# A change to a kernel

A Trainium2 kernel in raw Bass. Each change is traced through the code before it is run; then its result is given, and at the end why.

## The inputs

The reference program's inputs, by name, type and shape:

~~~text
L0_attn_x: float32 [4, 1024, 256]
L0_attn_w_qkv: float32 [768, 256]
L0_attn_b_qkv: float32 [768]
L0_attn_w_out: float32 [256, 256]
L0_attn_b_out: float32 [256]
L0_ffn_topk_idx: int32 [2, 128, 4]
L0_ffn_topk_weight: float32 [2, 128, 4]
L0_ffn_gate_weight: float32 [16, 176, 256]
L0_ffn_up_weight: float32 [16, 176, 256]
L0_ffn_down_weight: float32 [16, 256, 176]
L1_attn_w_qkv: float32 [256, 768]
L1_attn_b_qkv: float32 [768]
L1_attn_w_proj: float32 [256, 256]
L1_attn_b_proj: float32 [256]
L1_ffn_weight: float32 [256, 256]
L1_ffn_bias: float32 [256]
~~~

## The kernel

This version passes the check below. Parts that the changes do not touch are left out, as marked.

~~~python
from contextlib import ExitStack
import numpy as np
import concourse.bass as bass
from concourse import mybir
F32 = mybir.dt.float32
BF16 = mybir.dt.bfloat16
I32 = mybir.dt.int32
ALU = mybir.AluOpType
ACT = mybir.ActivationFunctionType
AX_X = mybir.AxisListType.X
P = 128
B, S, D = 4, 1024, 256
NH, HD = 16, 16
DC = D // P
NT = B * S // P
TB = S // P
NG = 4
GH = NH // NG
VW = P // GH
C = 512
NE, FI, TOPK = 16, 176, 4
FC = FI // 2
MT_TILES = 2
EPS = 1e-5
MASKED = -1e30
OFFSET = 16.0
PARTS = 3
QK_ROWS = 6 * HD
POS_ROWS = 12
MAX_ROWS = PARTS
K_MAX = QK_ROWS + POS_ROWS
K_EXP = K_MAX + MAX_ROWS
Q_RUNS = [(0, 0, 3), (3, 0, 2), (5, 0, 1)]
K_RUNS = [(0, 0), (1, 0), (2, 0), (3, 1), (4, 1), (5, 2)]
LOADS = len(Q_RUNS) + len(K_RUNS) + 3
SLOTS = 4
LEAD = 11
# ... lines 38 to 44 stand in the diff
        for n in range(1, 5):
            per = 4 // n if n < 3 else 1
            for h in range(0, GH, per):
                units.append((cls, list(range(h, h + per)), 4 * cls + n - 1, cls * C, n * P))
    for qb in range(4, 8):
        for h in range(GH):
            units.append((2, [h], qb, 0, C))
    return units
# ... lines 53 to 60 stand in the diff
        units = [("M", g, i) for i in range(len(MAX_UNITS))]
        ahead += units[:3] + [("T", g - 1)] + units[3:] + [("F", g)]
    per_group = len(MAX_UNITS) + 2
    assert ORDER.count("M") == per_group
    def real(steps):
        return [s for s in steps if 0 <= s[1] < GROUPS]
    at = per_group + LEAD
    before, groups = real(ahead[:at]), []
    for g in range(GROUPS):
        own = {"E": iter([("E", g, n, h) for n in range(len(BLOCKS)) for h in range(GH)]),
               "V": iter([("V", g, n) for n in range(len(BLOCKS))]),
               "M": iter(ahead[at:at + per_group])}
        at += per_group
        steps = []
        for kind in ORDER:
            steps.append(next(own[kind]))
            if kind == "V" and BLOCKS[steps[-1][2]] in ((3, 0), (7, 1)):
                steps.append(("O", g, BLOCKS[steps[-1][2]][1]))
        assert all(next(i, None) is None for i in own.values())
        groups.append(real(steps))
    return before, groups
def relative(groups, it):
    return [(s[0], s[1] - NG * it, *s[2:]) for group in groups[NG * it:NG * (it + 1)] for s in group]
BEFORE, STEPS = attention_steps()
BODY = relative(STEPS, 0)
LAST = relative(STEPS, B - 1)
assert BODY == relative(STEPS, 1) == relative(STEPS, B - 2)
def banks(steps):
    return sum(s[0] in "MT" for s in steps)
def sandwich(nc, io, out):
    with ExitStack() as ctx:
        def sb(name, shape, dt=F32):
            return ctx.enter_context(nc.sbuf_tensor(name, shape, dt))
        in_use = []
        def sem(name):
            in_use.append(nc.alloc_semaphore(name))
            return in_use[-1]
        def stage_ends():
            nc.clear_and_free_semaphores(in_use)
            nc.all_engine_barrier()
            in_use.clear()
        q_dram = nc.dram_tensor("q_parts", [B, NG, PARTS, HD, GH, S], BF16).ap()
        k_dram = nc.dram_tensor("k_parts", [B, NG, PARTS, HD, GH, S], BF16).ap()
        v_dram = nc.dram_tensor("values", [B, NG, P, TB, P], F32).ap()
        o_dram = nc.dram_tensor("heads", [B, NG, P, S], F32).ap()
        i_dram = nc.dram_tensor("inverses", [B * NH, S], F32).ap()
        x = sb("x", [P, NT, D])
        w_qkv = sb("w_qkv", [P, 2, DC, 3 * D])
        b_qk = sb("b_qk", [P, 2, 4])
        b_v = sb("b_v", [P, 2, D])
        w_out = sb("w_out", [P, 2, DC, D])
        b_out = sb("b_out", [P, 2, D])
        ident = sb("ident", [P, P])
        ident_b = sb("ident_b", [P, P], BF16)
        mask_max = sb("mask_max", [P, P], BF16)
        eps = sb("eps", [P, 1])
        stats = sb("stats", [P, 2, 4, 6])
        moments = sb("moments", [P, 2, 4, 2])
        rstd = sb("rstd", [P, 2, 4])
        shift = sb("shift", [P, 2, 4])
        norm = sb("norm", [P, 2, 4, D])
        normT = sb("normT", [P, 2, DC * C])
# ... lines 123 to 154 stand in the diff
                q_dram=q_dram, k_dram=k_dram, v_dram=v_dram, o_dram=o_dram, pos_q=io["pos_q"], pos_k=io["pos_k"]))
            stage_ends()
            project_out(nc, sem, layer, dict(
                x=x, w_out=w_out, b_out=b_out, eps=eps, stats=stats, moments=moments, rstd=rstd, shift=shift, norm=norm, big=big, o_dram=o_dram, i_dram=i_dram))
            stage_ends()
            if layer == 0:
                experts(nc, sem, io, dict(
                    x=x, ident=ident, eps=eps, stats=stats, moments=moments, rstd=rstd, shift=shift, norm=norm, normT=normT,
                    big=big, ring=ring, accs=accs))
                stage_ends()
        linear(nc, sem, io, out, dict(
            x=x, ident=ident, eps=eps, stats=stats, moments=moments, rstd=rstd, shift=shift, norm=norm, normT=normT,
            big=big, ring=ring))
def project_qkv(nc, sem, layer, t):
    x, norm, normT = t["x"], t["norm"], t["normT"]
    stats, moments, rstd = t["stats"], t["moments"], t["rstd"]
    big, ring, accs = t["big"], t["ring"], t["accs"]
    scale = (0.25, 0.0625)[layer]
    n = f"p{layer}_"
    stats_done = sem(n + "stats_done")
    stats_seen = sem(n + "stats_seen")
    moments_done = sem(n + "moments_done")
    std_done = sem(n + "std_done")
    rstd_done = sem(n + "rstd_done")
    norm_done = sem(n + "norm_done")
    transposed = sem(n + "transposed")
    normT_done = sem(n + "normT_done")
    qk_made = sem(n + "qk_made")
    qk_left = sem(n + "qk_left")
    rest_done = sem(n + "rest_done")
    mid_done = sem(n + "mid_done")
    low_done = sem(n + "low_done")
    v_made = sem(n + "v_made")
    v_left = sem(n + "v_left")
# ... lines 189 to 194 stand in the diff
          nc.Block() as block):
# ... lines 196 to 201 stand in the diff
            sp.sem_inc(stored[1], FREE)
            with sp.Fori(0, B) as b:
                for u in range(2):
                    k = 2 * b + u
                    for m in range(4):
                        sp.wait_ge(low_done, FREE + 4 * k + m + 1)
                        dram = (t["q_dram"], t["k_dram"])[m // 2]
                        for g in range(2):
                            dst = dram[bass.ds(b, 1), 2 * (m % 2) + g, :, :, :, u * C:(u + 1) * C]
                            sp.dma_start(dst.rearrange("b part r j t -> (b r j) part t"),
                                         parts[64 * g:64 * g + 64, u, m]).then_inc(stored[u], 16)
                    sp.wait_ge(v_left, FREE + 4 * k + 4)
                    for g in range(NG):
                        dst = t["v_dram"][bass.ds(b, 1), g, :, 4 * u:4 * u + 4, :]
                        sp.dma_start(dst.rearrange("b p s c -> (b p) s c"),
# ... lines 217 to 328 stand in the diff
    with ExitStack() as ctx:
        def sb(name, shape, dt=F32):
            return ctx.enter_context(nc.sbuf_tensor(n + name, shape, dt))
        qT = sb("qT", [P, SLOTS, GH, S], BF16)
        kT = sb("kT", [P, SLOTS, GH, S], BF16)
        val = sb("val", [P, SLOTS, TB, P])
        prob = sb("prob", [P, PROBS, GH, C])
        tops = sb("tops", [P, SLOTS, 3, 4, GH])
        rest = sb("rest", [P, SLOTS, 2 * 4 * GH])
        topp = sb("topp", [P, SLOTS, PARTS, GH, 8], BF16)
        topT = sb("topT", [PARTS * GH * 8, SLOTS, P], BF16)
        heads = sb("heads", [P, 2, C])
        arrived = [sem(n + f"arrived{i}") for i in range(SLOTS)]
        toprows = [sem(n + f"toprows{i}") for i in range(SLOTS)]
        ring_made = sem(n + "ring_made")
        ring_free = sem(n + "ring_free")
        scores_made = sem(n + "scores_made")
        scores_free = sem(n + "scores_free")
        prob_used = sem(n + "prob_used")
        heads_left = sem(n + "heads_left")
        top_merged = sem(n + "top_merged")
        top_high = sem(n + "top_high")
        top_rest = sem(n + "top_rest")
        top_mid = sem(n + "top_mid")
        top_low = sem(n + "top_low")
        stored = [sem(n + f"stored{i}") for i in range(2)]
        def loop(eng, run):
            run(BEFORE, 0, 0)
            with eng.Fori(0, B - 1) as it:
                run(BODY, it, banks(BEFORE))
            run(LAST, B - 1, banks(BEFORE))
# ... lines 360 to 364 left out
        with nc.Block() as block:
            @block.sync
            def _(sp):
                def load(it, g):
                    s, more = where(g)
                    b = bass.ds(it + more, 1)
                    for block0, part, count in Q_RUNS:
                        sp.dma_start(qT[block0 * HD:(block0 + count) * HD, s],
                                     t["q_dram"][b, s, part:part + count].rearrange("b a r j t -> (b a r) j t"))\
                            .then_inc(arrived[s], 16)
                    for block0, part in K_RUNS:
                        sp.dma_start(kT[block0 * HD:(block0 + 1) * HD, s],
                                     t["k_dram"][b, s, part].rearrange("b r j t -> (b r) j t"))\
                            .then_inc(arrived[s], 16)
                    sp.dma_start(qT[QK_ROWS:K_MAX, s], t["pos_q"][layer, s]).then_inc(arrived[s], 16)
                    sp.dma_start(kT[QK_ROWS:K_EXP, s], t["pos_k"][layer, s]).then_inc(arrived[s], 16)
                    sp.dma_start(val[:, s], t["v_dram"][b, s].rearrange("b p k c -> (b p) k c"))\
                        .then_inc(arrived[s], 16)
                def run(steps, it, first):
                    r = 0
                    for step in steps:
                        g = step[1]
                        s, more = where(g)
# ... lines 388 to 396 left out
                        if step[0] == "O":
                            qc = step[2]
                            sp.wait_ge(heads_left, 2 + 2 * (NG * it + g) + qc + 1)
                            dst = t["o_dram"][bass.ds(it, 1), g, :, qc * C:(qc + 1) * C]
                            sp.dma_start(dst.rearrange("b r t -> (b r) t"), heads[:, qc, :])\
                                .then_inc(stored[qc], 16)
# ... lines 403 to 405 left out
                for i in range(SLOTS):
                    sp.sem_inc(toprows[i], FREE)
                for qc in range(2):
                    sp.sem_inc(stored[qc], FREE)
# ... lines 410 to 412 left out
                for qc in range(2):
                    sp.wait_ge(stored[qc], FREE + 16 * GROUPS)
            @block.tensor
            def _(pe):
                pe.sem_inc(prob_used, PROBS)
                def run(steps, it, first):
                    r = 0
                    for step in steps:
                        g = step[1]
                        s, more = where(g)
# ... lines 423 to 427 left out
                        if step[0] == "M":
                            cls, hs, qb, k0, keys = MAX_UNITS[step[2]]
                            if step[2] == 0:
                                pe.wait_ge(arrived[s], 16 * LOADS * (it + more + 1))
                            pe.wait_ge(ring_free, made + 1)
                            for i, h in enumerate(hs):
                                cols = ring[:, bank, i * keys:(i + 1) * keys]
                                last = nc.tensor.matmul(cols, qT[0:K_MAX, s, h, qb * P:(qb + 1) * P],
                                                        kT[0:K_MAX, s, h, k0:k0 + keys],
                                                        start=i == 0, stop=cls == 2, skip_group_check=True)
                                if cls < 2:
                                    last = nc.tensor.matmul(cols[:, keys - P:keys], t["ident_b"][:], t["mask_max"][:],
                                                            start=False, stop=True, skip_group_check=True)
                            last.then_inc(ring_made, 1)
                        if step[0] == "T":
                            pe.wait_ge(top_low, G + 1)
                            pe.wait_ge(ring_free, made + 1)
                            nc.tensor.transpose(ring[:, bank, 0:P // 2].bitcast(BF16)[0:PARTS * GH * 8, :],
                                                topp[:, s].rearrange("p a h q -> p (a h q)"), t["ident_b"][:])\
                                .then_inc(ring_made, 1)
                        if step[0] == "E":
# ... lines 449 to 452 left out
                            if n == 0 and h == 0:
                                pe.wait_ge(toprows[s], FREE + 16 * PARTS * (it + more + 1))
                            pe.wait_ge(scores_free, e + 1)
                            q0, q1 = max(kb * P, qc * C), (qc + 1) * C
                            last = nc.tensor.matmul(scores[:, slot, 0:q1 - q0],
# ... lines 458 to 460 left out
                            last.then_inc(scores_made, 1)
                        if step[0] == "V":
# ... lines 463 to 465 left out
                            if n in DIAGONAL:
                                pe.wait_ge(causal, TB * G + DIAGONAL.index(n) + 1)
# ... lines 468 to 471 left out
                            q0, q1 = max(kb * P, qc * C), (qc + 1) * C
                            for h in range(GH):
                                last = nc.tensor.matmul(accs[h * VW:(h + 1) * VW, qc, q0 - qc * C:C],
                                                        val[:, s, kb, h * VW:(h + 1) * VW],
# ... lines 476 to 478 left out
                            last.then_inc(prob_used, 1)
                loop(pe, run)
            @block.scalar
            def _(act):
                act.sem_inc(scores_free, DEPTH)
                act.sem_inc(heads_left, 2)
                def run(steps, it, _):
                    for step in steps:
                        G = NG * it + step[1]
                        if step[0] == "E":
# ... lines 489 to 492 left out
                            width = (qc + 1) * C - max(kb * P, qc * C)
# ... lines 494 to 498 left out
                        if step[0] == "O":
                            qc = step[2]
                            act.wait_ge(prob_used, PROBS + n_blocks * G + BLOCKS.index((4 * qc + 3, qc)) + 1)
                            act.wait_ge(stored[qc], FREE + 16 * G)
                            nc.scalar.copy(heads[:, qc, :], accs[:, qc, :]).then_inc(heads_left, 1)
                loop(act, run)
            @block.vector
            def _(dve):
                dve.sem_inc(ring_free, DEPTH)
                def run(steps, it, first):
                    r = 0
                    for step in steps:
                        g = step[1]
                        s, more = where(g)
# ... lines 513 to 518 left out
                        if step[0] == "M":
                            cls, hs, qb, _, keys = MAX_UNITS[step[2]]
                            nc.vector.reduce_max(
                                tops[:, s, cls, qb % 4, hs[0]:hs[-1] + 1],
                                ring[:, bank, 0:len(hs) * keys].rearrange("p (h k) -> p h k", k=keys),
                                axis=AX_X).then_inc(ring_free, 1)
                        if step[0] == "F":
# ... lines 526 to 533 left out
                            nc.vector.tensor_scalar(part(0), top, OFFSET, -1.0, ALU.add, ALU.mult)\
                                .then_inc(top_high, 1)
                            dve.wait_ge(top_high, G + 1)
                            nc.vector.scalar_tensor_tensor(left, top, OFFSET, part(0), ALU.add, ALU.add)\
                                .then_inc(top_rest, 1)
                            dve.wait_ge(top_rest, G + 1)
                            nc.vector.tensor_scalar(part(1), left, -1.0, None, ALU.mult).then_inc(top_mid, 1)
                            dve.wait_ge(top_mid, G + 1)
                            nc.vector.scalar_tensor_tensor(part(2), left, -1.0, part(1), ALU.mult, ALU.subtract)\
                                .then_inc(top_low, 1)
                        if step[0] == "T":
                            dve.wait_ge(toprows[s], FREE + 16 * PARTS * (it + more))
                            nc.vector.tensor_copy(topT[:, s, :],
                                                  ring[:, bank, 0:P // 2].bitcast(BF16)[0:PARTS * GH * 8, :])\
# ... lines 548 to 550 left out
            def _(pool):
                def run(steps, it, _):
                    for step in steps:
                        if step[0] == "E" and step[2] in DIAGONAL and step[3] == GH - 1:
                            G, n = NG * it + step[1], step[2]
                            pool.wait_ge(scores_free, DEPTH + GH * (n_blocks * G + n + 1))
                            pool.sem_inc(exps_seen, 1)
# ... lines 558 to 562 left out
def project_out(nc, sem, layer, t):
    x, y = t["x"], t["norm"]
    stats, moments, rstd, shift, big = t["stats"], t["moments"], t["rstd"], t["shift"], t["big"]
    n = f"o{layer}_"
# ... lines 567 to 570 left out
    scaled = sem(n + "scaled")
    y_made = sem(n + "y_made")
    y_left = sem(n + "y_left")
    stats_done = sem(n + "stats_done")
    stats_seen = sem(n + "stats_seen")
    moments_done = sem(n + "moments_done")
    std_done = sem(n + "std_done")
    rstd_done = sem(n + "rstd_done")
# ... lines 579 to 581 left out
    with (nc.sbuf_tensor(n + "heads_in", [P, 2, DC, C], F32) as heads_in,
          nc.sbuf_tensor(n + "inverse", [P, 2, DC, C], F32) as inverse,
          nc.sbuf_tensor(n + "denominators", [P, C], F32) as den, nc.Block() as block):
        rows = t["o_dram"].rearrange("b g (j r) t -> (b g j) r t", r=VW)
        halves = t["i_dram"].rearrange("h (u t) -> (h u) t", u=2)
        @block.sync
        def _(sp):
            sp.dma_start(den[:], rows[:, HD, :].rearrange("h (u t) -> h u t", u=2)).then_inc(den_loaded, 16)
# ... lines 590 to 592 left out
            with sp.Fori(0, B) as b:
                for u in range(2):
                    sp.wait_ge(y_made, FREE + 4 * b)
                    for c in range(DC):
                        heads = bass.ds(NH * b + c * NH // 2, NH // 2)
                        sp.dma_start(heads_in[:, u, c], rows[heads, 0:HD, u * C:(u + 1) * C])\
                            .then_inc(arrived[u], 16)
                        src = t["i_dram"][heads, u * C:(u + 1) * C].rearrange("h (o t) -> h o t", o=1)
                        sp.dma_start(inverse[:, u, c], src.to_broadcast([NH // 2, HD, C])).then_inc(arrived[u], 16)
        @block.gpsimd
        def _(pool):
            with pool.Fori(0, B) as b:
                for u in range(2):
                    pool.wait_ge(arrived[u], 16 * 2 * DC * (b + 1))
                    nc.gpsimd.tensor_tensor(heads_in[:, u], heads_in[:, u], inverse[:, u], ALU.mult)\
                        .then_inc(scaled, 1)
        @block.tensor
        def _(pe):
            pe.sem_inc(y_made, FREE)
            with pe.Fori(0, B) as b:
                for u in range(2):
                    pe.wait_ge(scaled, 2 * b + u + 1)
                    pe.wait_ge(y_left, FREE + 4 * b)
                    for s in range(4):
                        for c in range(DC):
                            last = nc.tensor.matmul(big[:, u, s * D:(s + 1) * D],
                                                    heads_in[:, u, c, s * P:(s + 1) * P], t["w_out"][:, layer, c, :],
                                                    start=c == 0, stop=c == DC - 1)
                        if s % 2:
                            last.then_inc(y_made, 1)
        @block.vector
        def _(dve):
            dve.sem_inc(y_left, FREE)
            dve.sem_inc(x_done, FREE)
            dve.wait_ge(den_loaded, 16)
            nc.vector.reciprocal(den[:], den[:]).then_inc(den_inverted, 1)
            with dve.Fori(0, B) as b:
                for u in range(2):
                    k = 2 * b + u
                    for half in range(2):
# ... lines 633 to 635 left out
                        nc.vector.tensor_tensor(
                            y[:, u, 2 * half:2 * half + 2, :],
                            big[:, u, half * C:(half + 1) * C].rearrange("p (s d) -> p s d", d=D),
                            t["b_out"][:, layer:layer + 1, :].to_broadcast([P, 2, D]), ALU.add).then_inc(y_left, 1)
                    dve.wait_ge(y_left, FREE + 2 * k + 2)
                    for s in range(4):
                        nc.vector.bn_stats(stats[:, u, s, :], y[:, u, s, :]).then_inc(stats_done, 1)
                    dve.wait_ge(stats_done, 4 * k + 4)
                    dve.sem_inc(stats_seen, 1)
                    for s in range(4):
                        nc.vector.bn_aggr(moments[:, u, s, :], stats[:, u, s, :]).then_inc(moments_done, 1)
                for u in range(2):
                    k = 2 * b + u
                    dve.wait_ge(std_done, k + 1)
                    nc.vector.reciprocal(rstd[:, u, :], rstd[:, u, :]).then_inc(rstd_done, 1)
                    dve.wait_ge(rstd_done, k + 1)
                    nc.vector.scalar_tensor_tensor(shift[:, u, :], moments[:, u, :, 0], -1.0, rstd[:, u, :],
                                                   ALU.mult, ALU.mult).then_inc(shift_done, 1)
                for u in range(2):
                    k = 2 * b + u
                    for s in range(4):
                        dve.wait_ge(y_done, 4 * k + s + 1)
                        here = x[:, bass.ds(8 * b + 4 * u + s, 1), :]
                        nc.vector.tensor_tensor(here, here, y[:, u, s:s + 1, :], ALU.add).then_inc(x_done, 1)
        @block.scalar
        def _(act):
            with act.Fori(0, B) as b:
                for u in range(2):
                    act.wait_ge(moments_done, 4 * (2 * b + u) + 4)
                    nc.scalar.activation(rstd[:, u, :], moments[:, u, :, 1], ACT.Sqrt, bias=t["eps"][:, 0:1])\
                        .then_inc(std_done, 1)
                for u in range(2):
                    k = 2 * b + u
                    act.wait_ge(shift_done, k + 1)
                    for s in range(4):
                        nc.scalar.activation(y[:, u, s, :], y[:, u, s, :], ACT.Identity,
                                             bias=shift[:, u, s:s + 1], scale=rstd[:, u, s:s + 1])\
                            .then_inc(y_done, 1)
def experts(nc, sem, io, t):
    x, norm, normT, big, ring, accs = t["x"], t["norm"], t["normT"], t["big"], t["ring"], t["accs"]
    stats, moments, rstd, shift = t["stats"], t["moments"], t["rstd"], t["shift"]
    nt = MT_TILES
    with ExitStack() as ctx:
        def sb(name, shape, dt=F32):
            return ctx.enter_context(nc.sbuf_tensor("e_" + name, shape, dt))
        w_in = sb("w_in", [P, 2, DC, 2 * FI])
# ... lines 682 to 695 left out
        moments_done = sem("e_moments_done")
        std_done = sem("e_std_done")
        share_done = sem("e_share_done")
        norm_done = sem("e_norm_done")
        transposed = sem("e_transposed")
        normT_done = sem("e_normT_done")
# ... lines 702 to 709 left out
        with nc.Block() as block:
            @block.sync
            def _(sp):
                sp.dma_start(idx[:], io["topk_idx"].rearrange("(n p) k -> p n k", p=P)).then_inc(routing, 16)
                sp.dma_start(chosen_w[:], io["topk_weight"].rearrange("(n p) k -> p n k", p=P)).then_inc(routing, 16)
                sp.dma_start(expert_no[:], io["expert_no"]).then_inc(routing, 16)
# ... lines 716 to 724 left out
            def _(dve):
                dve.sem_inc(act_done, FREE)
                dve.sem_inc(actT_done, FREE)
# ... lines 728 to 735 left out
                dve.sem_inc(moments_done, 1)
                dve.wait_ge(std_done, 1)
                link(nc.vector.reciprocal(rstd[:, 0, 0:nt], rstd[:, 0, 0:nt]))
                for s in range(nt):
                    nc.vector.tensor_scalar(norm[:, 0, s, :], x[:, s, :], moments[:, 0, s, 0:1], rstd[:, 0, s:s + 1],
                                            ALU.subtract, ALU.mult).then_inc(norm_done, 1)
# ... lines 742 to 752 left out
                dve.sem_inc(share_done, 1)
                dve.wait_ge(transposed, 1)
                nc.vector.tensor_copy(normT[:, 0, 0:DC * nt * P], big[:, 0, 0:DC * nt * P]).then_inc(normT_done, 1)
                with dve.Fori(0, NE // 2) as i:
                    for e in range(2):
                        dve.wait_ge(gate_done, nt * (2 * i + e) + nt)
                        dve.wait_ge(act_transposed, FREE + 2 * i)
                        for s in range(nt):
                            nc.vector.scalar_tensor_tensor(
                                act_in[:, e, s, :], gated[:, e, s, :], share[:, s, 0, bass.ds(2 * i + e, 1)],
                                big[:, e, s * C + FI:s * C + 2 * FI], ALU.mult, ALU.mult).then_inc(act_done, 1)
                    for e in range(2):
                        dve.wait_ge(act_transposed, FREE + 2 * i + e + 1)
                        dve.wait_ge(down_done, FREE + 2 * i)
                        nc.vector.tensor_copy(act_inT[:, e].rearrange("p c t -> p (c t)"),
                                              ring[0:FC, e, :]).then_inc(actT_done, 1)
# ... lines 769 to 773 left out
                dve.sem_inc(moments_done, 1)
                dve.wait_ge(std_done, 2)
# ... lines 776 to 781 left out
            def _(act):
                def root(n):
                    act.wait_ge(moments_done, n)
                    nc.scalar.activation(rstd[:, 0, 0:nt], moments[:, 0, 0:nt, 1], ACT.Sqrt, bias=t["eps"][:, 0:1])\
                        .then_inc(std_done, 1)
# ... lines 787 to 796 left out
            def _(pe):
                pe.sem_inc(down_done, FREE)
                pe.sem_inc(act_transposed, FREE)
                pe.wait_ge(norm_done, nt)
                for s in range(nt):
                    for c in range(DC):
                        last = nc.tensor.transpose(big[:, 0, (c * nt + s) * P:(c * nt + s + 1) * P],
                                                   norm[:, 0, s, c * P:(c + 1) * P], t["ident"][:])
                last.then_inc(transposed, 1)
                pe.wait_ge(normT_done, 1)
# ... lines 807 to 809 left out
                with pe.Fori(0, NE // 2) as i:
                    for e in range(2):
                        pe.wait_ge(w_arrived[e], 32 * (i + 1))
                        pe.wait_ge(act_done, FREE + nt * 2 * i)
                        for s in range(nt):
                            for c in range(DC):
                                last = nc.tensor.matmul(big[:, e, s * C:s * C + 2 * FI],
                                                        normT[:, 0, (c * nt + s) * P:(c * nt + s + 1) * P],
                                                        w_in[:, e, c, :], start=c == 0, stop=c == DC - 1)
                            last.then_inc(in_made, 1)
                    for e in range(2):
                        pe.wait_ge(act_done, FREE + nt * (2 * i + e) + nt)
                        pe.wait_ge(actT_done, FREE + 2 * i)
                        for c in range(2):
                            for s in range(nt):
                                last = nc.tensor.transpose(ring[0:FC, e, (c * nt + s) * P:(c * nt + s + 1) * P],
                                                           act_in[:, e, s, c * FC:(c + 1) * FC], t["ident"][:])
                        last.then_inc(act_transposed, 1)
                    for e in range(2):
                        pe.wait_ge(actT_done, FREE + 2 * i + e + 1)
                        for s in range(nt):
                            for c in range(2):
                                last = nc.tensor.matmul(accs[:, 0, s * D:(s + 1) * D],
                                                        act_inT[:, e, c, s * P:(s + 1) * P], w_down[:, e, c, :],
                                                        start=False, stop=True, skip_group_check=True)
                        last.then_inc(down_done, 1)
def linear(nc, sem, io, out, t):
    x, norm, normT, big, ring = t["x"], t["norm"], t["normT"], t["big"], t["ring"]
    stats, moments, rstd, shift = t["stats"], t["moments"], t["rstd"], t["shift"]
    with ExitStack() as ctx:
# ... lines 840 to 846 left out
        bias = sb("bias", [P, 1, D])
# ... lines 848 to 851 left out
        loaded = sem("l_loaded")
# ... lines 853 to 857 left out
        stats_done = sem("l_stats_done")
        stats_seen = sem("l_stats_seen")
        moments_done = sem("l_moments_done")
        std_done = sem("l_std_done")
        rstd_done = sem("l_rstd_done")
        norm_done = sem("l_norm_done")
        transposed = sem("l_transposed")
        normT_done = sem("l_normT_done")
# ... lines 866 to 876 left out
        with nc.Block() as block:
            @block.sync
            def _(sp):
                sp.dma_start(w[:], io["w_ffn"].rearrange("(c p) i -> p c i", p=P)).then_inc(loaded, 16)
                sp.dma_start(bias[:, 0, :], io["b_ffn"]).then_inc(loaded, 16)
                with sp.Fori(0, B) as b:
                    for u in range(2):
                        sp.wait_ge(x_done, FREE + 8 * b + 4 * u + 4)
                        dst = out[bass.ds(b, 1), u * C:(u + 1) * C, :]
                        sp.dma_start(dst.rearrange("b (s p) d -> p (b s) d", p=P),
                                     x[:, bass.ds(8 * b + 4 * u, 4), :]).then_inc(written, 16)
                sp.wait_ge(written, 16 * 2 * B)
            @block.scalar
            def _(act):
                act.wait_ge(loaded, 32)
# ... lines 892 to 894 left out
                with act.Fori(0, B) as b:
                    for u in range(2):
                        act.wait_ge(moments_done, 4 * (2 * b + u) + 4)
                        nc.scalar.activation(rstd[:, u, :], moments[:, u, :, 1], ACT.Sqrt, bias=t["eps"][:, 0:1])\
                            .then_inc(std_done, 1)
                    for u in range(2):
                        act.wait_ge(transposed, FREE + 2 * b + u + 1)
                        act.wait_ge(y_made, FREE + 4 * b)
                        nc.scalar.copy(normT[:, u, :], big[:, u, :]).then_inc(normT_done, 1)
# ... lines 904 to 907 left out
                    for u in range(2):
                        k = 2 * b + u
                        act.wait_ge(shift_done, k + 1)
                        for s in range(4):
                            nc.scalar.activation(y[:, u, s, :], y[:, u, s, :], ACT.Identity,
                                                 bias=shift[:, u, s:s + 1], scale=rstdy[:, u, s:s + 1])\
                                .then_inc(y_done, 1)
            @block.vector
            def _(dve):
                dve.sem_inc(norm_done, FREE)
                dve.sem_inc(y_left, FREE)
                dve.sem_inc(x_done, FREE)
# ... lines 920 to 987 left out
            def _(pe):
# ... lines 989 to 991 left out
                for co in range(DC):
                    for ci in range(DC):
                        last = nc.tensor.transpose(ring[:, 0, ci * D + co * P:ci * D + (co + 1) * P],
# ... lines 995 to 997 left out
                with pe.Fori(0, B) as b:
                    for u in range(2):
# ... lines 1000 to 1002 left out
                        for s in range(4):
                            for c in range(DC):
                                last = nc.tensor.transpose(big[:, u, c * C + s * P:c * C + (s + 1) * P],
                                                           norm[:, u, s, c * P:(c + 1) * P], t["ident"][:])
                        last.then_inc(transposed, 1)
                    for u in range(2):
                        k = 2 * b + u
                        pe.wait_ge(normT_done, k + 1)
                        for s in range(4):
                            for c in range(DC):
                                last = nc.tensor.matmul(big[:, u, s * D:(s + 1) * D],
# ... lines 1014 to 1049 left out
def layouts(a):
    order = np.arange(2 * D).reshape(4, 2, GH, HD).transpose(0, 1, 3, 2).reshape(-1)
    order = np.concatenate([order, np.arange(2 * D, 3 * D)])
    w_qkv = np.stack([a["L0_attn_w_qkv"].T, a["L1_attn_w_qkv"]])[:, :, order]
    b_qkv = np.stack([a["L0_attn_b_qkv"], a["L1_attn_b_qkv"]])
    w_out = np.stack([a["L0_attn_w_out"].T, a["L1_attn_w_proj"]])
# ... lines 1056 to 1077 left out
    io = {name: nc.dram_tensor(f"in_{name}", v.shape, mybir.dt.from_np(v.dtype), kind="ExternalInput").ap()
          for name, v in arrays.items()}
# ... lines 1080 to 1083 left out
~~~

## The check

Each version is built for the chip and then run in the instruction-level simulator with its race detector on. The run must end, and the outputs must be finite and agree with the reference within bounds. A version can fail by a data race, a semaphore race, a deadlock, NaN or inf, wrong values, a read of memory that it has not written, or a refusal by the build. The simulator fills memory that was never written with NaN and refuses most reads of bytes that still belong to an earlier tile.

## Change 1, to the kernel above

~~~diff
--- before.py
+++ after.py
@@ -38,7 +38,7 @@
 GROUPS = B * NG
 DEPTH = 3
 PROBS = 4
-FREE = 1
+FREE = 3
 def maximum_units():
     units = []
     for cls in (0, 1):
@@ -53,8 +53,8 @@
 MAX_UNITS = maximum_units()
 BLOCKS = [(kb, qc) for kb in range(TB) for qc in range(kb * P // C, S // C)]
 DIAGONAL = [BLOCKS.index((kb, kb * P // C)) for kb in range(TB)]
-ORDER = ("EEEMMEEMEMEEMEMEVEEEMMEEMEMEMEMEEMVEEEMMEMVEEEMMEMVEEEMMEMV"
-         "EEEMMEMVEEEMMEMMVEEEMMEMVEEEMVEMMMVMMVMMV")
+ORDER = ("EEEMMEEMEMEEMEVEEEMMEMEEMEMEMEMVEEEMMEEMEMVEEMEMEMVEEEMMEMVE"
+         "EEMMEMVEEEMMEMMVEEMEMEMVEEEVEMMVMMMVMVMM")
 def attention_steps():
     ahead = []
     for g in range(GROUPS + 2):
@@ -123,32 +123,28 @@
         psum = ctx.enter_context(nc.psum_tensor("psum", [P, 8, C], F32))
         big = psum[:, 0:4, :].rearrange("p (u h) c -> p u (h c)", u=2)
         ring, accs = psum[:, 4:6, :], psum[:, 6:8, :]
-        loaded = sem("loaded")
-        scaled = sem("scaled")
+        loaded, weights_loaded, rest_loaded, eps_set = (sem(name) for name in (
+            "loaded", "weights_loaded", "rest_loaded", "eps_set"))
+        small = [(ident[:], io["ident"]), (b_qk[:], io["b_qk"]), (b_v[:], io["b_v"])]
+        later = [(w_qkv[:, 1], io["w_qkv"][:, 1]), (w_out[:], io["w_out"]), (b_out[:], io["b_out"]), (ident_b[:], io["ident_b"]),
+                 (mask_max[:], io["mask_max"])]
         with nc.Block() as block:
-            loads = [(x[:], io["x"].rearrange("(t p) d -> p t d", p=P)),
-                     (w_qkv[:], io["w_qkv"]), (b_qk[:], io["b_qk"]), (b_v[:], io["b_v"]),
-                     (w_out[:], io["w_out"]), (b_out[:], io["b_out"]),
-                     (ident[:], io["ident"]), (ident_b[:], io["ident_b"]),
-                     (mask_max[:], io["mask_max"])]
             @block.sync
             def _(sp):
-                for dst, src in loads:
+                for dst, src in small:
                     sp.dma_start(dst, src).then_inc(loaded, 16)
-                sp.wait_ge(loaded, 16 * len(loads))
+                sp.dma_start(w_qkv[:, 0], io["w_qkv"][:, 0]).then_inc(weights_loaded, 16)
+                for dst, src in later:
+                    sp.dma_start(dst, src).then_inc(rest_loaded, 16)
             @block.vector
             def _(dve):
-                nc.vector.memset(eps[:], EPS).then_inc(scaled, 1)
-                dve.wait_ge(loaded, 16 * len(loads))
-                for layer in range(2):
-                    nc.vector.tensor_scalar(b_qk[:, layer, 0:2], b_qk[:, layer, 0:2], (0.25, 0.0625)[layer], None,
-                                            ALU.mult).then_inc(scaled, 1)
-        stage_ends()
+                nc.vector.memset(eps[:], EPS).then_inc(eps_set, 1)
         for layer in range(2):
             project_qkv(nc, sem, layer, dict(
                 x=x, w_qkv=w_qkv, b_qk=b_qk, b_v=b_v, ident=ident, eps=eps, stats=stats, moments=moments, rstd=rstd,
                 norm=norm, normT=normT, big=big, ring=ring, accs=accs,
-                q_dram=q_dram, k_dram=k_dram, v_dram=v_dram))
+                q_dram=q_dram, k_dram=k_dram, v_dram=v_dram, x_dram=io["x"], loaded=loaded, loads=len(small),
+                weights_loaded=weights_loaded, rest_loaded=rest_loaded, rest_loads=len(later), eps_set=eps_set))
             stage_ends()
             attend(nc, sem, layer, dict(
                 ident_b=ident_b, mask_max=mask_max, psum=psum,
@@ -189,6 +185,9 @@
     stored = [sem(n + f"stored{u}") for u in range(2)]
     ones_set = sem(n + "ones_set")
     stores = 4 * 2 + NG
+    if layer == 0:
+        x_arrived = sem(n + "x_arrived")
+        bias_scaled = sem(n + "bias_scaled")
     with (nc.sbuf_tensor(n + "qk32", [P, 4, C], F32) as qk32,
           nc.sbuf_tensor(n + "parts", [P, 2, 4, PARTS, C], BF16) as parts,
           nc.sbuf_tensor(n + "values", [P, 2, 4, NG, P], F32) as values,
@@ -196,6 +195,12 @@
         @block.gpsimd
         def _(pool):
             nc.gpsimd.memset(values[:], 1.0).then_inc(ones_set, 1)
+            if layer == 0:
+                with pool.Fori(0, B) as b:
+                    pool.dma_start(x[:, bass.ds(TB * b, TB), :],
+                                   t["x_dram"][bass.ds(S * b, S), :].rearrange("(t p) d -> p t d", p=P))\
+                        .then_inc(x_arrived, 16)
+                    pool.wait_ge(x_arrived, 16 * (b + 1))
         @block.sync
         def _(sp):
             sp.sem_inc(stored[0], FREE)
@@ -217,112 +222,166 @@
                                      values[:, u, :, g, :]).then_inc(stored[u], 16)
             for u in range(2):
                 sp.wait_ge(stored[u], FREE + 16 * stores * B)
+            if layer == 0:
+                sp.wait_ge(t["rest_loaded"], 16 * t["rest_loads"])
         @block.vector
         def _(dve):
             dve.sem_inc(norm_done, FREE)
             dve.sem_inc(low_done, FREE)
             dve.sem_inc(v_left, FREE)
+            def statistics(b, u):
+                k = 2 * b + u
+                if layer == 0:
+                    dve.wait_ge(x_arrived, 16 * (b + 1))
+                dve.wait_ge(norm_done, FREE + 8 * b)
+                for s in range(4):
+                    nc.vector.bn_stats(stats[:, u, s, :], x[:, bass.ds(8 * b + 4 * u + s, 1), :])\
+                        .then_inc(stats_done, 1)
+                dve.wait_ge(stats_done, 4 * k + 4)
+                dve.sem_inc(stats_seen, 1)
+                for s in range(4):
+                    nc.vector.bn_aggr(moments[:, u, s, :], stats[:, u, s, :]).then_inc(moments_done, 1)
+            def normalise(b, u):
+                k = 2 * b + u
+                dve.wait_ge(std_done, k + 1)
+                nc.vector.reciprocal(rstd[:, u, :], rstd[:, u, :]).then_inc(rstd_done, 1)
+                dve.wait_ge(rstd_done, k + 1)
+                dve.wait_ge(transposed, FREE + 2 * b)
+                for s in range(4):
+                    nc.vector.tensor_scalar(norm[:, u, s:s + 1, :], x[:, bass.ds(8 * b + 4 * u + s, 1), :],
+                                            moments[:, u, s, 0:1], rstd[:, u, s:s + 1],
+                                            ALU.subtract, ALU.mult).then_inc(norm_done, 1)
+            def split(b, u, m):
+                k = 2 * b + u
+                dve.wait_ge(qk_left, FREE + 2 * (4 * k + m) + 2)
+                nc.vector.tensor_tensor(qk32[:, m, :], qk32[:, m, :], parts[:, u, m, 0, :], ALU.subtract)\
+                    .then_inc(rest_done, 1)
+                dve.wait_ge(rest_done, 4 * k + m + 1)
+                nc.vector.tensor_copy(parts[:, u, m, 1, :], qk32[:, m, :]).then_inc(mid_done, 1)
+                dve.wait_ge(mid_done, 4 * k + m + 1)
+                nc.vector.tensor_tensor(parts[:, u, m, 2, :], qk32[:, m, :], parts[:, u, m, 1, :],
+                                        ALU.subtract).then_inc(low_done, 1)
+            def value(b, u, s):
+                dve.wait_ge(v_made, FREE + 2 * (2 * b + u) + s // 2 + 1)
+                if s == 0:
+                    dve.wait_ge(stored[u], FREE + 16 * stores * b)
+                dst = values[:, u, s].rearrange("p g (j c) -> p (g j) c", c=VW)[:, :, 0:HD]
+                nc.vector.tensor_tensor(
+                    dst, accs[:, s // 2, s % 2 * D:s % 2 * D + D].rearrange("p (h d) -> p h d", d=HD),
+                    t["b_v"][:, layer, :].rearrange("p (h d) -> p h d", d=HD), ALU.add).then_inc(v_left, 1)
+            def chunk(b, u, more):
+                if more:
+                    statistics(b + 1, u)
+                split(b, u, 0)
+                if more:
+                    normalise(b + 1, u)
+                for m in range(1, 4):
+                    split(b, u, m)
+                for s in range(4):
+                    value(b, u, s)
+            for u in range(2):
+                statistics(0, u)
+            for u in range(2):
+                normalise(0, u)
             dve.wait_ge(ones_set, 1)
-            with dve.Fori(0, B) as b:
+            if layer == 0:
+                dve.wait_ge(t["loaded"], 16 * t["loads"])
+                for other in range(2):
+                    nc.vector.tensor_scalar(t["b_qk"][:, other, 0:2], t["b_qk"][:, other, 0:2], (0.25, 0.0625)[other],
+                                            None, ALU.mult).then_inc(bias_scaled, 1)
+            with dve.Fori(0, B - 1) as b:
                 for u in range(2):
-                    k = 2 * b + u
-                    dve.wait_ge(norm_done, FREE + 8 * b)
-                    for s in range(4):
-                        nc.vector.bn_stats(stats[:, u, s, :], x[:, bass.ds(8 * b + 4 * u + s, 1), :])\
-                            .then_inc(stats_done, 1)
-                    dve.wait_ge(stats_done, 4 * k + 4)
-                    dve.sem_inc(stats_seen, 1)
-                    for s in range(4):
-                        nc.vector.bn_aggr(moments[:, u, s, :], stats[:, u, s, :]).then_inc(moments_done, 1)
-                for u in range(2):
-                    k = 2 * b + u
-                    dve.wait_ge(std_done, k + 1)
-                    nc.vector.reciprocal(rstd[:, u, :], rstd[:, u, :]).then_inc(rstd_done, 1)
-                    dve.wait_ge(rstd_done, k + 1)
-                    dve.wait_ge(transposed, FREE + 2 * b)
-                    for s in range(4):
-                        nc.vector.tensor_scalar(norm[:, u, s:s + 1, :], x[:, bass.ds(8 * b + 4 * u + s, 1), :],
-                                                moments[:, u, s, 0:1], rstd[:, u, s:s + 1],
-                                                ALU.subtract, ALU.mult).then_inc(norm_done, 1)
-                for u in range(2):
-                    k = 2 * b + u
-                    for m in range(4):
-                        dve.wait_ge(qk_left, FREE + 2 * (4 * k + m) + 2)
-                        nc.vector.tensor_tensor(qk32[:, m, :], qk32[:, m, :], parts[:, u, m, 0, :], ALU.subtract)\
-                            .then_inc(rest_done, 1)
-                        dve.wait_ge(rest_done, 4 * k + m + 1)
-                        nc.vector.tensor_copy(parts[:, u, m, 1, :], qk32[:, m, :]).then_inc(mid_done, 1)
-                        dve.wait_ge(mid_done, 4 * k + m + 1)
-                        nc.vector.tensor_tensor(parts[:, u, m, 2, :], qk32[:, m, :], parts[:, u, m, 1, :],
-                                                ALU.subtract).then_inc(low_done, 1)
-                    for s in range(4):
-                        dve.wait_ge(v_made, FREE + 2 * k + s // 2 + 1)
-                        if s == 0:
-                            dve.wait_ge(stored[u], FREE + 16 * stores * b)
-                        dst = values[:, u, s].rearrange("p g (j c) -> p (g j) c", c=VW)[:, :, 0:HD]
-                        nc.vector.tensor_tensor(
-                            dst, accs[:, s // 2, s % 2 * D:s % 2 * D + D].rearrange("p (h d) -> p h d", d=HD),
-                            t["b_v"][:, layer, :].rearrange("p (h d) -> p h d", d=HD), ALU.add).then_inc(v_left, 1)
+                    chunk(b, u, True)
+            for u in range(2):
+                chunk(B - 1, u, False)
         @block.scalar
         def _(act):
             act.sem_inc(normT_done, FREE)
             act.sem_inc(qk_left, FREE)
-            with act.Fori(0, B) as b:
+            def root(b, u):
+                act.wait_ge(moments_done, 4 * (2 * b + u) + 4)
+                nc.scalar.activation(rstd[:, u, :], moments[:, u, :, 1], ACT.Sqrt, bias=t["eps"][:, 0:1])\
+                    .then_inc(std_done, 1)
+            def copy(b, u):
+                act.wait_ge(transposed, FREE + 2 * b + u + 1)
+                act.wait_ge(v_made, FREE + 2 * (2 * b + u - 1))
+                nc.scalar.copy(normT[:, u, :], big[:, u, :]).then_inc(normT_done, 1)
+            def evacuate(b, u, m):
+                k = 2 * b + u
+                act.wait_ge(qk_made, 4 * k + m + 1)
+                act.wait_ge(low_done, FREE + 4 * k)
+                for dst in (qk32[:, m, :], parts[:, u, m, 0, :]):
+                    nc.scalar.activation(dst, ring[:, m % 2, :], ACT.Identity, bias=t["b_qk"][:, layer, m:m + 1],
+                                         scale=scale if m < 2 else 1.0).then_inc(qk_left, 1)
+            def chunk(b, u, more):
+                act.wait_ge(stored[u], FREE + 16 * stores * b)
+                evacuate(b, u, 0)
+                if more:
+                    root(b + 1, u)
+                for m in range(1, 4):
+                    evacuate(b, u, m)
+                if more:
+                    copy(b + 1, u)
+            if layer == 0:
+                act.wait_ge(t["eps_set"], 1)
+            for u in range(2):
+                root(0, u)
+            for u in range(2):
+                copy(0, u)
+            if layer == 0:
+                act.wait_ge(bias_scaled, 2)
+            with act.Fori(0, B - 1) as b:
                 for u in range(2):
-                    act.wait_ge(moments_done, 4 * (2 * b + u) + 4)
-                    nc.scalar.activation(rstd[:, u, :], moments[:, u, :, 1], ACT.Sqrt, bias=t["eps"][:, 0:1])\
-                        .then_inc(std_done, 1)
-                for u in range(2):
-                    act.wait_ge(transposed, FREE + 2 * b + u + 1)
-                    act.wait_ge(v_made, FREE + 4 * b)
-                    nc.scalar.copy(normT[:, u, :], big[:, u, :]).then_inc(normT_done, 1)
-                for u in range(2):
-                    k = 2 * b + u
-                    act.wait_ge(stored[u], FREE + 16 * stores * b)
-                    for m in range(4):
-                        act.wait_ge(qk_made, 4 * k + m + 1)
-                        act.wait_ge(low_done, FREE + 4 * k)
-                        for dst in (qk32[:, m, :], parts[:, u, m, 0, :]):
-                            nc.scalar.activation(dst, ring[:, m % 2, :], ACT.Identity,
-                                                 bias=t["b_qk"][:, layer, m:m + 1],
-                                                 scale=scale if m < 2 else 1.0).then_inc(qk_left, 1)
+                    chunk(b, u, True)
+            for u in range(2):
+                chunk(B - 1, u, False)
         @block.tensor
         def _(pe):
             pe.sem_inc(transposed, FREE)
             pe.sem_inc(v_made, FREE)
-            with pe.Fori(0, B) as b:
+            def transpose(b, u):
+                pe.wait_ge(norm_done, FREE + 4 * (2 * b + u) + 4)
+                pe.wait_ge(normT_done, FREE + 2 * b)
+                for s in range(4):
+                    for c in range(DC):
+                        last = nc.tensor.transpose(big[:, u, c * C + s * P:c * C + (s + 1) * P],
+                                                   norm[:, u, s, c * P:(c + 1) * P], t["ident"][:])
+                last.then_inc(transposed, 1)
+            def products(b, u):
+                k = 2 * b + u
+                pe.wait_ge(normT_done, FREE + k + 1)
+                for m in range(4):
+                    if u or m >= 2:
+                        pe.wait_ge(qk_left, FREE + 2 * (4 * k + m - 1))
+                    else:
+                        pe.wait_ge(qk_left, FREE + 16 * b)
+                    for c in range(DC):
+                        last = nc.tensor.matmul(ring[:, m % 2, :],
+                                                t["w_qkv"][:, layer, c, m * P:(m + 1) * P],
+                                                normT[:, u, c * C:(c + 1) * C], start=c == 0, stop=c == DC - 1)
+                    last.then_inc(qk_made, 1)
+                for s in range(4):
+                    if s % 2 == 0:
+                        pe.wait_ge(v_left, FREE + 4 * k)
+                    for c in range(DC):
+                        last = nc.tensor.matmul(accs[:, s // 2, s % 2 * D:s % 2 * D + D],
+                                                normT[:, u, c * C + s * P:c * C + (s + 1) * P],
+                                                t["w_qkv"][:, layer, c, 2 * D:3 * D],
+                                                start=c == 0, stop=c == DC - 1)
+                    if s % 2:
+                        last.then_inc(v_made, 1)
+            if layer == 0:
+                pe.wait_ge(t["loaded"], 16 * t["loads"])
+            for u in range(2):
+                transpose(0, u)
+            if layer == 0:
+                pe.wait_ge(t["weights_loaded"], 16)
+            with pe.Fori(0, B - 1) as b:
                 for u in range(2):
-                    k = 2 * b + u
-                    pe.wait_ge(norm_done, FREE + 4 * k + 4)
-                    pe.wait_ge(normT_done, FREE + 2 * b)
-                    for s in range(4):
-                        for c in range(DC):
-                            last = nc.tensor.transpose(big[:, u, c * C + s * P:c * C + (s + 1) * P],
-                                                       norm[:, u, s, c * P:(c + 1) * P], t["ident"][:])
-                    last.then_inc(transposed, 1)
-                for u in range(2):
-                    k = 2 * b + u
-                    pe.wait_ge(normT_done, FREE + k + 1)
-                    for m in range(4):
-                        if u or m >= 2:
-                            pe.wait_ge(qk_left, FREE + 2 * (4 * k + m - 1))
-                        else:
-                            pe.wait_ge(qk_left, FREE + 16 * b)
-                        for c in range(DC):
-                            last = nc.tensor.matmul(ring[:, m % 2, :],
-                                                    t["w_qkv"][:, layer, c, m * P:(m + 1) * P],
-                                                    normT[:, u, c * C:(c + 1) * C], start=c == 0, stop=c == DC - 1)
-                        last.then_inc(qk_made, 1)
-                    for s in range(4):
-                        if s % 2 == 0:
-                            pe.wait_ge(v_left, FREE + 4 * k)
-                        for c in range(DC):
-                            last = nc.tensor.matmul(accs[:, s // 2, s % 2 * D:s % 2 * D + D],
-                                                    normT[:, u, c * C + s * P:c * C + (s + 1) * P],
-                                                    t["w_qkv"][:, layer, c, 2 * D:3 * D],
-                                                    start=c == 0, stop=c == DC - 1)
-                        if s % 2:
-                            last.then_inc(v_made, 1)
+                    products(b, u)
+                    transpose(b + 1, u)
+            for u in range(2):
+                products(B - 1, u)
 def attend(nc, sem, layer, t):
     scores, ring, accs = t["psum"][:, 0:DEPTH, :], t["psum"][:, DEPTH:2 * DEPTH, :], t["psum"][:, 6:8, :]
     n = f"a{layer}_"
~~~

### Trace

**Step 1. Hunks in order.**
- FREE goes from 1 to 3: every semaphore preset by `sem_inc(…, FREE)`.
- ORDER: the interleaving of E, M and V steps in `attend`.
- First block: x is no longer loaded there. `loaded` covers ident, b_qk and b_v; `weights_loaded` covers w_qkv[:,0]; `rest_loaded` covers five loads; `eps_set` replaces `scaled`. The final wait, the bias scaling and `stage_ends()` go.
- `project_qkv`: new `x_arrived` and `bias_scaled`; pool loads x per batch; SP waits `rest_loaded`.
- DVE, ACT and PE are rewritten as a pipeline over stats, moments, rstd, norm, normT, qk32, parts, values, big (banks 0-3), ring (4, 5) and accs (6, 7).

**Step 2. Does FREE=3 break a wait?** Printed presets and waits both name FREE, so both sides shift by 2. The new wait is `act.wait_ge(v_made, FREE + 2 * (2 * b + u - 1))`. For k=0 it asks for 1, which the preset of 3 meets; with FREE=1 it would have asked for -1. k=1 asks for 3, the preset itself. Waits in the omitted lines cannot be checked.

**Step 3. ORDER counts.** MAX_UNITS has 11 units per class for two classes, plus 16, so 38, and 40 M slots are needed. BLOCKS has 12 entries, so 48 E and 12 V. The new string in segments ending at V:
- E: 9, 9, 6, 4, 4, 4, 4, 4, 3, 1, 0, 0 = 48.
- M: 5, 7, 4, 3, 3, 3, 4, 3, 2, 3, 1, plus 2 trailing = 40.
- V: 12.

Both asserts hold.

**Step 4. Can ORDER deadlock?** The E count before each V is 9, 18, 24, 28, 32, 36, 40, 44, 47, 48, 48, 48, against needs of 4, 8, …, 48, so each V follows its four E. With PROBS=4, block n may be exponentiated only after V(n-4). Before V1, E has reached block 4, which needs V0, already issued. Before V3 it is block 6 with V2 issued; before V8 it is block 11 with V7 issued. No E runs more than three blocks past the last V, so `scores_free` cannot wait on a later PE instruction.

**Step 5. Does M/T/F placement shift?** `ahead` gives 38 units, one T and one F per group, and LEAD is unchanged. T(g) lies at index 3 of the next group, inside the 11 lead steps, so it precedes the first E of g. M and T per body number 4·39=156, a multiple of 3, so the bank rotation stays whole. All engines take one step list. The trailing MM after O(1) only adds M work behind the last V. SP's load lines are left out and not judged.

**Step 6. Who orders the initial loads now?**
- ident: PE waits `loaded` for 16·3=48 before the first transpose.
- w_qkv[:,0]: PE waits `weights_loaded` 16 before products.
- b_v and b_qk: DVE waits 48 before scaling. ACT waits `bias_scaled` 2 before the first `evacuate`, which also covers unscaled columns 2 and 3.
- w_qkv[:,1], w_out, b_out, ident_b, mask_max: SP waits 16·5=80 on `rest_loaded` before the stage ends; layer 0 projection reads none of them.
- eps: ACT waits `eps_set` before `root(0, 0)`.

Several DMAs share one semaphore, but only full totals are awaited. The Trainium skill's DMA page says intermediate values do not identify landed data, and none is used.

**Step 7. Are clears ordered?** The four early semaphores stay in `in_use` until the layer 0 stage ends. Each reaches its total under a wait inside the project block, `x_arrived` included: pool waits 16, 32, 48, 64. `bias_scaled` is awaited at 2. Layer 1 refers to none of them.

**Step 8. x by the pool queue.** Trip b writes tiles 8b to 8b+7 from rows 1024b on, shapes [128, 8, 256] on both sides, fp32 to fp32. The four trips cover 32 tiles. Pool waits for each DMA before the next, so 16(b+1) means batch b. `statistics` waits 16(b+1) before `bn_stats`, and `normalise` follows on the same engine. In chunk(0,0) the value asked is 32, and at b=2 it is 64. A GpSimd DMA is allowed to SBUF, and 1024 rows is a modest descriptor count.

**Step 9. DVE small buffers.** Is stats or moments overwritten early? `statistics(b+1,0)` waits norm_done FREE+8(b+1). normalise(b,0) and (b,1) were issued in the prior trip, or the prologue for b=0, so the wait can be met. It proves moments and rstd of batch b were consumed. The aggregates reading stats were also complete, since `std_done` followed `moments_done`. ACT's `root(b+1,u)` waits on moments made after that point, so rstd is free.

**Step 10. norm and big.** normalise(b+1,u) waits transposed FREE+2(b+1): both transposes of b. PE issues transpose(b,1) after products(b-1,1), whose partners DVE already issued. transpose(b+1,u) waits norm_done FREE+4(2(b+1)+u)+4, exactly that normalise, and normT_done FREE+2(b+1), both copies of b. ACT issued copy(b,1) in the previous trip, so no cycle. Banks 0, 1 and 2, 3 are free of ACT reads when PE writes.

**Step 11. normT.** copy for k overwrites half u, read by products k-2. v_made then stands at FREE+2(k-1), which is the number awaited; k=2 asks FREE+2, products(0,0) complete. The last v_made follows that chunk's matmuls, and the skill's tensor page states matmuls complete in program order.

**Step 12. qk32, ring, parts, accs.** evacuate waits low_done FREE+4k, all splits of k-1. PE for ring index i=4k+m waits the evacuation of i-2, count 2(i-1), or 16b at u=0, m<2, all earlier ones. `stored[u]` FREE+192b guards parts and values; SP's 8+4 stores per trip match. PE waits v_left FREE+4k before either accs bank; value waits v_made FREE+2k+s//2+1.

**Step 13. Cross-engine cycle at k=0.** DVE: statistics(1,0) needs norm_done 3+8=11, met by the prologue. split 0 needs qk_left 3+2, from ACT evacuate 0, from PE products(0,0). ACT then does root(1,0), whose moments precede split 0. normalise(1,0) follows; ACT evacuates 1-3, and copy(1,0) waits transpose(1,0) after products(0,0). Of ACT, the latter needs only work already ahead on it. The last trip is the same without b+1; batch 3's normalise came from trip 2. Totals agree: transposed 8, normT_done 8, norm_done 32.

**Step 14. Weighing.** No fault appears. The riskiest access is ACT's early overwrite of normT[:,u] in `copy(b+1,u)`, closed by `act.wait_ge(v_made, FREE + 2 * (2 * b + u - 1))`. What remains is the omitted attend code under the new ORDER. The forecast is a pass.

Verdict before the run: it passes the check (chance of passing: 86 in 100).

### Result

The version passed the check.

## Why change 1 passed

A near version deadlocked:

~~~text
DeadlockException: Deadlock detected!
simulate(): machine quiescent with 15 timeline(s) still parked — deadlock:
  Core 0: ACT waits for PE, PE waits for ACT.
  The program has branches, so an instruction said to be still to come may never run.
  Core 0: ACT is stuck at I-700 (TensorCopy, kernel.py:308): p0_v_made (Sem117) is 3 and must be >= 5. PE I-849 (Matmult, kernel.py:367) adds 1 on each pass of its loop, and PE is stuck in that loop at I-905; 7 more instructions would add to it.
[cut]
~~~

From that version to this one:

~~~diff
--- before.py
+++ after.py
@@ -39,5 +39,5 @@
 DEPTH = 3
 PROBS = 4
-FREE = 1
+FREE = 3
 def maximum_units():
     units = []
@@ -305,5 +305,5 @@
             def copy(b, u):
                 act.wait_ge(transposed, FREE + 2 * b + u + 1)
-                act.wait_ge(v_made, FREE + 4 * b)
+                act.wait_ge(v_made, FREE + 2 * (2 * b + u - 1))
                 nc.scalar.copy(normT[:, u, :], big[:, u, :]).then_inc(normT_done, 1)
             def evacuate(b, u, m):
~~~

The tightest place is ACT's `copy(b + 1, u)` inside `chunk`. For chunk k it overwrites `normT[:, u, :]`, last read by `products` of chunk k-2. `act.wait_ge(v_made, FREE + 2 * (2 * b + u - 1))` asks for exactly the count after k-2: each chunk adds 2, so k=2 asks 3+2=5, and `products(0, 0)` brings `v_made` from 3 to 5.

The near version asked `FREE + 4 * b` with `FREE = 1`. Called as `copy(1, 0)`, that is 5, while `products(0, 0)` had brought `v_made` only to 3. This is the message's "is 3 and must be >= 5". The missing 2 come from `products(0, 1)`. At m=2 it waits qk_left FREE+10, but ACT's four evacuations of chunk 0 give only FREE+8, and the next, `evacuate(0, 1, 0)`, stands behind the stuck copy. The message says ACT and PE wait for each other; that PE's I-905 is this m=2 product is likely, as its semaphore is cut.

`FREE = 3` goes with the new formula: at k=0 it asks FREE-2, which is 1, where the old preset would give -1 (that combination: not run). The rule comes from the code: a wait moved ahead may ask only for work that does not depend on later instructions of the waiting engine.

On a chip. No chip run of this version is shown, and a pass in the simulator leaves that open.

The trace in hindsight. The forecast was right. Step 11 decided it, with step 13 for the order between ACT and PE; the count FREE+2 for k=2 recounts correctly. Step 13 did not follow `products(0, 1)`, where the near version closed its cycle.

Step 4 is false in "No E runs more than three blocks past the last V": before V1 the E steps reach block 4 with V0 the last V, four blocks past, and likewise block 6 after V2. Four is the most, which PROBS=4 allows.

Step 3's M list, "5, 7, 4, 3, 3, 3, 4, 3, 2, 3, 1", lacks the 0 of the ninth segment; the total of 40 stands.

Steps 4 and 5 rested partly on left-out `attend` lines. The pass settles that doubt and step 2's about unseen waits, for the simulator only.

To carry over. When a loop is software-pipelined and a helper is called for b + 1, recompute each wait for that call: together they must cover the last reader of the overwritten buffer, yet ask for nothing that depends on later work of the same engine. Check the first trips against the preset too.
